# A change to a kernel

A Trainium2 kernel in raw Bass. Each change is traced through the code before it is run; then its result is given, and at the end why.

## The inputs

The reference program's inputs, by name, type and shape:

~~~text
L0_attn_hidden_states: float32 [2, 1024, 256]
L0_attn_Wq: float32 [256, 256]
L0_attn_Wk: float32 [256, 256]
L0_attn_Wv: float32 [256, 256]
L0_attn_Wo: float32 [256, 256]
L0_attn_splat_positions: float32 [16, 8, 16]
L0_attn_splat_directions: float32 [16, 8, 16]
L0_attn_splat_log_scales: float32 [16, 8]
L0_attn_splat_log_amplitudes: float32 [16, 8]
L0_attn_directional_strength: float32 []
L0_attn_position_sensitivity: float32 []
L0_attn_gsa_strength: float32 []
L0_ffn_gate_w: float32 [256, 768]
L0_ffn_up_w: float32 [256, 768]
L0_ffn_down_w: float32 [768, 256]
L0_ffn_gate_scale: float32 [768]
L0_ffn_up_scale: float32 [768]
L0_ffn_down_scale: float32 [256]
L1_attn_memory: float32 [256, 128]
L1_attn_Wq: float32 [1024, 256]
L1_attn_Wk: float32 [1024, 128]
L1_attn_Wv: float32 [1024, 128]
L1_attn_Wo: float32 [256, 1024]
L1_attn_log_beta: float32 [8]
L1_attn_g_state: float32 [256]
L1_attn_b_state: float32 [256]
L1_attn_g_mem: float32 [128]
L1_attn_b_mem: float32 [128]
L1_ffn_ln1_w: float32 [256]
L1_ffn_ln2_w: float32 [256]
L1_ffn_kv_d_w: float32 [256, 64]
L1_ffn_q_d_w: float32 [256, 64]
L1_ffn_k_u_w: float32 [64, 128]
L1_ffn_v_u_w: float32 [64, 256]
L1_ffn_q_u_w: float32 [64, 128]
L1_ffn_rope_k_w: float32 [256, 128]
L1_ffn_rope_q_w: float32 [64, 128]
L1_ffn_o_w: float32 [256, 256]
L1_ffn_sh_gate: float32 [256, 128]
L1_ffn_sh_up: float32 [256, 128]
L1_ffn_sh_down: float32 [128, 256]
L1_ffn_r_gate: float32 [7, 256, 128]
L1_ffn_r_up: float32 [7, 256, 128]
L1_ffn_r_down: float32 [7, 128, 256]
L1_ffn_router_w: float32 [256, 7]
L1_ffn_router_b: float32 [7]
~~~

## The kernel

This version passes the check below. Parts that the changes do not touch are left out, as marked.

~~~python
from collections import deque
from contextlib import ExitStack, contextmanager
from itertools import islice
import numpy as np
import concourse.bass as bass
from concourse import mybir
F32 = mybir.dt.float32
F32R = mybir.dt.float32r
BF16 = mybir.dt.bfloat16
U32 = mybir.dt.uint32
ALU = mybir.AluOpType
ACT = mybir.ActivationFunctionType
X_AXIS = mybir.AxisListType.X
P = 128
B, S, D = 2, 1024, 256
T = B * S
NT = T // P
DC = D // P
# ... lines 19 to 33 left out
class Kernel:
    def __init__(self, nc, ctx, ins, out):
        self.nc, self.ctx, self.ins, self.out = nc, ctx, ins, out
# ... lines 37 to 52 left out
    def sems(self, names):
        return [self.sem(n) for n in names.split()]
    def sb(self, name, shape, dt=F32):
        self.n += 1
        return self.scopes[-1].enter_context(self.nc.sbuf_tensor(f"{name}_{self.n}", shape, dt))
# ... lines 58 to 73 left out
class Stage:
# ... lines 75 to 83 left out
    def sp(self, e):
        pass
# ... lines 86 to 123 left out
        by = k.mask_by[:].rearrange("p a s n -> p (a s) n")
# ... lines 125 to 153 left out
class FirstNorm(Stage):
# ... lines 155 to 160 left out
            self.xn = [k.sb("xn", [P, D]) for _ in range(2)]
            self.pt = [k.ps("pt", [P, DC, P]) for _ in range(2)]
# ... lines 163 to 167 left out
    def sp(self, e):
        k = self.k
        e.dma_start(k.x[:, 0:NT // 2], k.ins["x_a"]).then_inc(self.x_loaded, 16)
        e.dma_start(k.x[:, NT // 2:], k.ins["x_b"]).then_inc(self.x_loaded, 16)
        e.dma_start(self.wv[:], k.ins["wv0"]).then_inc(self.wv_loaded, 16)
        for n, (tile, name) in enumerate(zip(self.rounding.raw, ("gate_w", "up_w", "down_w"))):
            e.dma_start(tile[:], k.ins[name]).then_inc(self.rounding.loaded, 16)
            if n == 0:
                for weight, source in self.rest.weights():
                    e.dma_start(weight[:], k.ins[source]).then_inc(self.rest.loaded, 16)
        w = self.rounding
        for tile, name in ((w.gs, "gate_s"), (w.us, "up_s"), (w.dsc, "down_s")):
            e.dma_start(tile[:], k.ins[name]).then_inc(w.scales_loaded, 16)
# ... lines 181 to 242 left out
class QueriesAndKeys(Stage):
# ... lines 244 to 270 left out
    def sp(self, e):
        k = self.k
        for n in range(self.ROUNDS):
            i, s = n // 2, n % 2
            scratch, cols = (k.rec_q, k.rec_k)[s], slice((i % 2) * 512, (i % 2) * 512 + 512)
            for c in range(DC):
                e.wait_ge(self.lo_made, 2 * n + c + 1)
                for r, t in ((0, self.hi), (HD, self.lo)):
                    h0 = (i // 2) * H + c * 8
                    e.dma_start(scratch[h0:h0 + 8, r:r + HD, cols], f32(t[s][c][:])).then_inc(self.sent[2 * s + c], 16)
            e.wait_ge(self.f_steps, 6 * (n + 1))
            for r in range(4):
                h0 = (i // 2) * H
                e.dma_start(scratch[h0:h0 + H, 2 * HD + r * NS:2 * HD + (r + 1) * NS, cols],
                            f32(self.fs[s][r][:])).then_inc(self.f_sent[s], 16)
# ... lines 286 to 429 left out
        self.gs, self.us, self.dsc = k.sb("gs", [P, FC]), k.sb("us", [P, FC]), k.sb("dsc", [P, D])
        self.loaded, self.scales_loaded, self.steps = k.sems("loaded scales_loaded steps")
# ... lines 432 to 468 left out
class SwiGLU(Stage):
# ... lines 470 to 479 left out
            self.py = [k.ps("py", [P, D]) for _ in range(2)]
# ... lines 481 to 485 left out
        self.gate_in, self.up_in, self.silu_made, self.fused, self.fh_made, self.fl_made, self.down_in, self.scaled, self.added = k.sems(
            "gate_in up_in silu_made fused fh_made fl_made down_in scaled added")
# ... lines 488 to 521 left out
    def sp(self, e):
        self.first.send(e)
# ... lines 524 to 577 left out
    def pool(self, e):
        k = self.k
        for n in range(NT):
# ... lines 581 to 583 left out
            e.tensor_tensor(k.x[:, n, :], k.x[:, n, :], self.y[n % 2][:], ALU.add).then_inc(self.added, 1)
class Together(Stage):
# ... lines 586 to 599 left out
    def sp(self, e):
        for part in self.parts:
            part.sp(e)
# ... lines 603 to 605 left out
class AttentionOperands:
    def __init__(self, k, kinds, scope, early):
# ... lines 608 to 617 left out
        self.loaded = [k.sem("loaded") for _ in range(3)]
# ... lines 619 to 629 left out
    def load(self, k, e, g):
        p = g % 3
        for w, (_, tile, at, first) in enumerate(self.of):
            u, q, keys = self.head(g, w), self.qs[p][:, tile, :], self.ks[p][:, tile, :]
            for t, r, src, n in ((q, 0, k.rec_q, 32), (q, 32, k.rec_q, 16), (keys, 0, k.rec_k, 16), (keys, 16, k.rec_k, 32)):
                e.dma_start(f32(t[at + r:at + r + n, :]), src[u, first:first + n, :]).then_inc(self.loaded[p], 16)
class AttentionStart(Stage):
# ... lines 637 to 645 left out
    def sp(self, e):
        t = self.t
        self.records.wait_stored(e)
        for p in range(t.early):
            e.wait_ge(self.made, 2 * (p + 1))
            t.load(self.k, e, p)
# ... lines 652 to 684 left out
class FirstMaxima:
    def __init__(self, k):
# ... lines 687 to 689 left out
        self.x_in, self.x_read, self.steps, self.whole, self.sent = k.sems("x_in x_read steps whole sent")
        self.px = None
    def product(self, e, n):
        if n:
            e.wait_ge(self.x_read, n)
        else:
            e.wait_ge(self.ops.loaded[0], 16 * self.ops.PARTS)
# ... lines 697 to 704 left out
    def row(self, e):
# ... lines 706 to 709 left out
        e.tensor_tensor(most[:, 0, 3::-2, :], most[:, 0, 3::-2, :], most[:, 0, 0:3:2, :],
                        ALU.subtract).then_inc(self.whole, 1)
# ... lines 712 to 730 left out
class Attention(Stage):
# ... lines 732 to 734 left out
    def __init__(self, k, operands, t, records, begun=None):
        self.k, self.ops, self.t, self.records = k, operands, t, records
        self.begun, self.before = begun, 0 if begun is None else 1
        self.order = self.ORDERS[operands.nk]
        self.vals, self.heads = k.vals, k.heads
        (self.x_in, self.x_read, self.max_whole, self.max_steps, self.row_sent, self.scored, self.exp_made, self.cut,
         self.summed, self.po_read, self.rec_steps, self.head_out) = k.sems(
            "x_in x_read max_whole max_steps row_sent scored exp_made cut summed po_read rec_steps head_out")
        self.place_made = k.sem("place_made")
        self.loaded = operands.loaded
# ... lines 745 to 765 left out
    def schedule(self):
        groups, n = self.ops.groups, len(self.blocks)
        if self.begun is None:
# ... lines 769 to 771 left out
        for g in range(groups):
            ahead = self.maxima(g + 1) if g + 1 < groups else iter(())
# ... lines 774 to 777 left out
            for what in self.order if g else self.first():
# ... lines 779 to 781 left out
                elif what == "m":
                    yield from islice(ahead, 1)
# ... lines 784 to 821 left out
    def sp(self, e):
        k, tl, t = self.k, self.ops, self.t
        for what, g, _, _ in self.units:
            if what == "load":
                if g < 3:
                    e.wait_ge(self.place_made, 2 * (g + 1 - tl.early))
                else:
                    e.wait_ge(self.scored, 48 * (g - 2))
                if g == tl.groups // B:
                    self.records.wait_stored(e)
                tl.load(k, e, g)
# ... lines 833 to 838 stand in the diff
            e.wait_ge(self.begun.sent, 16)
        e.wait_ge(self.row_sent, 16 * (tl.groups - self.before))
    def places(self, g, what, arg):
        at = self.units.index((what, g, None, arg))
        return sum(u[0] in ("max", "rows", "turn") for u in self.units[:at + 1])
    def pe(self, e):
        k, tl, ops = self.k, self.t, self.ops
        places, scores, maxed, std_place = 0, 0, -1, {}
        for what, g, w, arg in self.units:
# ... lines 848 to 851 left out
            if what == "max":
                if g > maxed:
                    e.wait_ge(self.loaded[p], 16 * ops.PARTS * (g // 3 + 1))
# ... lines 855 to 868 left out
            elif what == "scores":
# ... lines 870 to 873 left out
                if scores % 48 == 0:
                    if g or self.begun is None:
                        e.wait_ge(self.row_sent, 16 * (g + 1 - self.before))
                    else:
                        e.wait_ge(self.begun.sent, 16)
# ... lines 879 to 881 left out
                e.matmul(tl.pss[scores % 3][:, 512 - width:512], ops.ks[p][at:at + STACK + 1, tile, j * P:(j + 1) * P],
                         ops.qs[p][at:at + STACK + 1, tile, q1 - width:q1], start=fresh, stop=True,
                         skip_group_check=not fresh).then_inc(self.scored, 1)
# ... lines 885 to 906 left out
    def act(self, e):
        tl, n = self.t, len(self.blocks)
        scores = 0
        for what, g, w, arg in self.units:
            if what == "scores":
                width, _ = self.width(arg)
                e.wait_ge(self.scored, scores + 1)
# ... lines 914 to 923 left out
    def dve(self, e):
        tl = self.t
        places, turns, rec, most_steps = 0, 0, Steps(self.rec_steps), Steps(self.max_steps)
        for what, g, w, arg in self.units:
# ... lines 928 to 933 left out
            elif what == "rows":
# ... lines 935 to 937 left out
                if self.ops.nk == 2:
                    most_steps(least)
                    e.wait_ge(self.max_steps, most_steps.n)
                    e.tensor_tensor(most[:, 0, 3::-2, :], most[:, 0, 3::-2, :], most[:, 0, 0:3:2, :],
                                    ALU.subtract).then_inc(self.max_whole, 1)
# ... lines 943 to 990 left out
class OutputAndMemory(Stage):
    def __init__(self, k):
# ... lines 993 to 999 stand in the diff
            self.wq, self.wo = (k.sb(n, [P, HH, D]) for n in ("wq", "wo"))
            self.wk, self.wv = (k.sb(n, [P, HH, P]) for n in ("wk", "wv"))
# ... lines 1002 to 1005 left out
            self.pk, self.pv = k.ps("pk", [P, NM]), k.ps("pv", [P, NM])
            self.pa = [[k.ps("pa", [P, 2, D]) for _ in range(3)]]
# ... lines 1008 to 1026 stand in the diff
            e.wait_ge(self.o_made, t + 1)
            if t >= 3:
                e.wait_ge(self.added, t - 2)
            for c in range(DC):
                x = e.transpose(self.py[t % 3][:, 0, c * P:(c + 1) * P], self.o[t % 4][:, c * P:(c + 1) * P], k.ident[:])
            x.then_inc(self.turned, 1)
        def keys(h):
            if h:
                e.wait_ge(self.kt_made, h)
# ... lines 1036 to 1042 stand in the diff
                turn(t + 1)
            e.wait_ge(self.ot_made, t + 1)
            products(e, self.py[t % 3][:, 1], [(self.ot[t % 4][:, c, :], self.w[:, c, :])
                                               for c in range(DC)]).then_inc(self.y_in, 1)
        e.wait_ge(self.mem_normed, MC)
# ... lines 1048 to 1050 left out
        e.wait_ge(self.loaded, 128)
        e.wait_ge(self.mt_made, 1)
        e.wait_ge(self.added, NT)
# ... lines 1054 to 1068 left out
    def act(self, e):
        k = self.k
        for t in range(NT):
            if t == 12:
                e.wait_ge(self.mem_var, 1)
                half_root(k, e, self.mm.var).then_inc(self.mem_root, 1)
                e.wait_ge(self.loaded, 128)
                e.activation(self.beta[:], self.beta[:], ACT.Exp).then_inc(self.beta_made, 1)
            e.wait_ge(self.turned, t + 1)
            if t >= 4:
                e.wait_ge(self.y_in, t - 3)
            e.activation(self.ot[t % 4][:], self.py[t % 3][:, 0].rearrange("p (c q) -> p c q", c=DC),
                         ACT.Copy).then_inc(self.ot_made, 1)
        e.wait_ge(self.beta_halved, 1)
# ... lines 1083 to 1098 left out
        half_root(k, e, k.hop_scale).then_inc(self.h_roots, 1)
        half_root(k, e, k.rms).then_inc(self.h_roots, 1)
    def dve(self, e):
        k = self.k
        mem, of_x, of_h = Steps(self.mem_steps), Steps(self.x_steps), Steps(self.h_steps)
        for t in range(NT):
            if t == 8:
                e.wait_ge(self.loaded, 128)
                self.mm.start(e, self.mem, mem, range(MC))
                self.mm.finish(e, mem, self.mem_var)
            if t == 14:
                e.wait_ge(self.mem_root, 1)
                mem(e.reciprocal(self.mm.var[:], self.mm.var[:]))
                e.wait_ge(self.beta_made, 1)
                e.tensor_scalar(self.beta[:], self.beta[:], 0.5, None, ALU.mult).then_inc(self.beta_halved, 1)
                e.wait_ge(self.mem_steps, mem.n)
                for m in range(MC):
                    e.tensor_scalar(self.mn[:, m, :], self.mem[:, m, :], self.mm.mean[:, m:m + 1], self.mm.var[:, m:m + 1],
                                    ALU.subtract, ALU.mult).then_inc(self.mem_normed, 1)
            e.wait_ge(self.y_in, t + 1)
            e.tensor_tensor(k.x[:, t, :], k.x[:, t, :], self.py[t % 3][:, 1], ALU.add).then_inc(self.added, 1)
            if t:
                e.wait_ge(self.added, t)
# ... lines 1122 to 1124 left out
        e.wait_ge(self.added, NT)
# ... lines 1126 to 1137 left out
        for h in range(HH):
            for t in (2 * h, 2 * h + 1):
                e.tensor_scalar(k.h[:, t, :], k.x[:, t, :], self.mx.mean[:, t:t + 1], self.mx.var[:, t:t + 1],
                                ALU.subtract, ALU.mult).then_inc(self.h_made, 1)
# ... lines 1142 to 1149 left out
        of_h(e.tensor_copy(k.hop_mean[:], mean[:]))
        of_h(e.tensor_tensor(mean[:], mean[:], mean[:], ALU.mult))
        of_h(e.tensor_copy(k.hop_scale[:], var[:]))
        e.wait_ge(self.h_steps, of_h.n)
        e.tensor_tensor(k.rms[:], mean[:], var[:], ALU.add).then_inc(self.h_squares, 1)
        for n, root in enumerate((k.hop_scale, k.rms)):
            e.wait_ge(self.h_roots, n + 1)
            of_h(e.reciprocal(root[:], root[:]))
    def pool(self, e):
        for t in range(NT):
            if t >= 4:
                e.wait_ge(self.turned, t - 3)
            e.tensor_copy(self.o[t % 4][:].rearrange("p (h d) -> p h d", h=H),
                          self.heads[:, t // QT * H:(t // QT + 1) * H, t % QT, :]).then_inc(self.o_made, 1)
class Hopfield(Stage):
# ... lines 1165 to 1173 left out
                 26: [(22, 0), (22, 1)], 27: [(23, 0)]}
    def __init__(self, k):
        self.k = k
# ... lines 1177 to 1183 stand in the diff
            self.sw = [k.sb("sw", [P, 2, HH, NM]) for _ in range(self.CHAINS + 1)]
            self.ra, self.rp = [k.sb("ra", [P, NM, 2]) for _ in range(7)], [k.sb("rp", [P, NM, 2]) for _ in range(6)]
            self.top = [k.sb("top", [P, 16, 8]) for _ in chains]
# ... lines 1187 to 1190 left out
            self.tau = [k.sb("tau", [P, 16]) for _ in range(3)]
            self.m2, self.root, self.rec = ([k.sb(n, [P, w, 16]) for w in (1, 2)] for n in "m2 root rec".split())
            self.inv, self.w, self.y = (k.sb(n, [P, 2, 16]) for n in "inv w y".split())
# ... lines 1194 to 1203 stand in the diff
            "least_made first_made joint_made first_asked joint_asked first_root joint_root move_made next_move_made")
        self.summed, self.spread_made, self.pool_steps = k.sems("summed spread_made pool_steps")
    def tile(self, g, i):
        return 2 * (g % 4 + 4 * (g // 12)) + i
# ... lines 1208 to 1233 left out
        return [[] for _ in range(self.PAIRS + 1)]
    def view(self, g, q):
# ... lines 1236 to 1245 stand in the diff
        def turn(g, q):
            n = 8 * g + q
            e.wait_ge(self.cut_made, n + 1)
            if n >= 2:
                e.wait_ge(self.wt_made, n - 1)
            if q < 2 and self.begins(g + 4):
                e.wait_ge(self.xt_made, self.tile(g + 4, q) + 1)
            for h in range(2):
                for c in range(2):
                    x = e.transpose(self.pt[n % 2][:, 2 * h + c, :], self.view(g, q)[:, h, c * P:(c + 1) * P], k.ident[:])
            x.then_inc(self.turned, 1)
        def scores(g, i, half):
            n, step = 4 * g + 2 * i + half, g // 4 % 3
            if n >= 2:
                e.wait_ge(self.s_made, n - 1)
            if step:
                e.wait_ge(self.wt_made, 8 * (g - 4) + 4 * i + 2 * half + 2)
            else:
                e.wait_ge(self.xt_made, 2 * (g % 4 + 4 * (g // 12)) + i + 1)
            rhs = k.again if step else k.to_scores
            for h in range(4):
                for c in range(2):
                    lhsT = self.turned_view(g - 4, i, 4 * half + h, c) if step else self.xt[g % 4][:, i, c, :]
                    x = e.matmul(self.pss[n % 2][:, h, :], lhsT, rhs[:, 4 * half + h, c, :], start=c == 0, stop=c == 1)
            x.then_inc(self.scored, 1)
        def result(g, i, h):
# ... lines 1272 to 1276 left out
                x = e.matmul(self.pz[i][:], self.turned_view(g, i, h, c), k.to_out[:, h, c, :],
                             start=(h, c) == (0, 0), stop=(h, c) == (HH - 1, 1))
            if h == HH - 1:
                x.then_inc(self.y_in, 1)
        def state(g, i):
            n = self.tile(g, i)
            e.wait_ge(self.xn_made, n + 1)
            if n >= 2:
                e.wait_ge(self.xt_made, n - 1)
            if g >= 4:
                e.wait_ge(self.wt_made, 8 * (g - 4))
            for c in range(DC):
                x = e.transpose(self.pt[i][:, c, :], self.xn[n % 2][:, c * P:(c + 1) * P], k.ident[:])
            x.then_inc(self.state_in, 1)
        for i in range(2):
            state(0, i)
        for beat in range(-1, self.n + 3):
            results, q = self.results(beat), 0
            for what in self.PE_ORDER:
# ... lines 1296 to 1304 left out
                elif what == "x":
                    if self.begins(beat + 2):
                        for i in range(2):
                            state(beat + 2, i)
                elif beat + 1 < self.n:
                    scores(beat + 1, *divmod("abcd".index(what), 2))
    def act(self, e):
        e.drain()
        ra = 0
        def relus(g, r, q, n):
            self.wait_negated(e, g, r)
            if n >= 7:
                e.wait_ge(self.ra_read, n - 6)
# ... lines 1318 to 1320 left out
            x.then_inc(self.ra_made, 1)
# ... lines 1322 to 1328 left out
        def square(g, q):
            n = 8 * g + q
            e.wait_ge(self.turned, n + 1)
            e.activation(self.view(g, q).rearrange("p h n -> p (h n)"), self.pt[n % 2][:].rearrange("p a t -> p (a t)"),
                         ACT.Square).then_inc(self.wt_made, 1)
        def scores(g, i, half):
            n = 4 * g + 2 * i + half
            e.wait_ge(self.scored, n + 1)
            if self.ends(g - 5):
                e.wait_ge(self.y_in, self.tile(g - 5, i) + 1)
            e.activation(self.sw[g % 5][:, i, 4 * half:4 * half + 4, :], self.pss[n % 2][:], ACT.Copy).then_inc(self.s_made, 1)
        def cut(g, q):
# ... lines 1341 to 1344 left out
            x.then_inc(self.cut_made, 1)
# ... lines 1346 to 1372 left out
    def pool(self, e):
        e.drain()
        k = self.k
        e.memset(self.carry[:], 1.0).then_inc(self.consts, 1)
        for n in range(8):
            e.memset(self.share[:, n:n + 1], -1.0 / (n + 1)).then_inc(self.consts, 1)
            e.memset(self.spread[:, n:n + 1], (n + 1) ** -0.5).then_inc(self.consts, 1)
        e.wait_ge(self.consts, 17)
        e.memset(self.carry[:].rearrange("p (h n) -> p h n", n=8)[:, :, 0], 0.0).then_inc(self.consts, 1)
        rp, taus = 0, 0
        def state(g):
            for i in range(2):
                n = self.tile(g, i)
                if n >= 2:
                    e.wait_ge(self.state_in, n - 1)
                e.tensor_scalar(self.xn[n % 2][:], k.h[:, n, :], k.hop_mean[:, n:n + 1], k.hop_scale[:, n:n + 1],
                                ALU.subtract, ALU.mult).then_inc(self.xn_made, 1)
        def most(g, r):
            nonlocal rp, taus
            self.wait_negated(e, g, r)
            e.tensor_scalar(self.tau[r][:], self.negated(g, r), -1.0, 0.0, ALU.mult, ALU.add).then_inc(self.tau_made, 1)
# ... lines 1394 to 1398 left out
            e.wait_ge(self.tau_made, taus)
            for q in range(self.BY_ACT, self.PAIRS):
                if rp >= 6:
                    e.wait_ge(self.rp_read, rp - 5)
# ... lines 1403 to 1405 left out
                x.then_inc(self.rp_made, 1)
                rp += 1
        def spread(g):
            e.wait_ge(self.summed, g + 1)
            e.tensor_tensor(self.sums[:], self.sums[:], self.share[:].unsqueeze(1).to_broadcast([P, 16, 8]),
                            ALU.mult).then_inc(self.pool_steps, 1)
# ... lines 1412 to 1418 stand in the diff
                most(rounds[2], 2)
            if 1 <= beat <= self.n:
                spread(beat - 1)
            if 1 in rounds:
                most(rounds[1], 1)
            if self.begins(beat + 1):
                state(beat + 1)
            if 0 in rounds:
                most(rounds[0], 0)
    def start(self, e, g):
        e.wait_ge(self.top_made, 16 * (g + 1))
# ... lines 1430 to 1435 left out
    def first_step(self, e, g, step, read_a, read_p):
# ... lines 1437 to 1441 left out
        e.wait_ge(self.ra_read, read_a)
        e.wait_ge(self.rp_read, read_p)
# ... lines 1444 to 1455 left out
        at = step(e.tensor_tensor(root, z, root, ALU.subtract))
# ... lines 1457 to 1462 left out
    def joint_step(self, e, beat, step, read_a, read_p):
# ... lines 1464 to 1472 left out
        e.wait_ge(self.ra_read, read_a)
        e.wait_ge(self.rp_read, read_p)
# ... lines 1475 to 1489 left out
        at = step(e.tensor_tensor(y, z_old, z, ALU.subtract))
# ... lines 1491 to 1521 left out
    def dve(self, e):
        e.drain()
# ... lines 1524 to 1530 stand in the diff
                pass
        def moments(g, r, between):
            st = self.st[(g + 1 + r) % 2][:, r]
            pool, act = range(self.BY_ACT, self.PAIRS), range(self.BY_ACT)
            for q in [*pool, *act] if r != 1 else [*act, *pool]:
                if q < self.BY_ACT:
                    e.wait_ge(self.ra_made, self.bn_a + 1)
                    e.bn_stats(st[:, q, :], self.ra[self.bn_a % 7][:].rearrange("p n h -> p (n h)")).then_inc(self.ra_read, 1)
                    self.bn_a += 1
                else:
                    e.wait_ge(self.rp_made, self.bn_p + 1)
                    e.bn_stats(st[:, q, :], self.rp[self.bn_p % 6][:].rearrange("p n h -> p (n h)")).then_inc(self.rp_read, 1)
# ... lines 1543 to 1546 left out
        def largest(g, i, half, between):
            n = 4 * g + 2 * i + half
            e.wait_ge(self.s_made, n + 1)
            for h in range(4 * half, 4 * half + 4):
                e.max(self.top[g % 4][:, 8 * i + h, :], self.sw[g % 5][:, i, h, :]).then_inc(self.top_made, 1)
                next(between, None)
        def state(g, i):
            n = self.tile(g, i)
            e.wait_ge(self.state_in, n + 1)
# ... lines 1556 to 1563 stand in the diff
            e.wait_ge(self.y_in, n + 1)
            e.tensor_tensor(k.x[:, n, :], k.x[:, n, :], self.pz[i][:], ALU.add).then_inc(self.y_out, 1)
        for i in range(2):
            state(0, i)
        late = iter(())
        for beat in self.beats():
# ... lines 1570 to 1583 left out
            if w is not None:
                largest(w, 0, 0, joint)
            if self.begins(beat + 1):
                for i in range(2):
                    state(beat + 1, i)
            if w is not None:
# ... lines 1590 to 1596 left out
            if w is not None:
# ... lines 1598 to 1601 left out
class LatentProjections(Stage):
    PARTS = ((0, 0), (1, 0), (0, 1), (1, 1))
    stores_go_on = True
    def __init__(self, k, operands, place):
# ... lines 1606 to 1610 left out
        with k.scope():
# ... lines 1612 to 1615 left out
            self.xn = [k.sb("xn", [P, D]) for _ in range(8)]
# ... lines 1617 to 1619 left out
            self.pt = [k.ps("pt", [P, DC, P]) for _ in range(2)]
# ... lines 1621 to 1623 left out
        (self.ln_loaded, self.wd_loaded, self.w_loaded, self.rope_loaded, self.hi_made, self.lo_made, self.xn_by_dve,
         self.xn_by_act, self.turned, self.xh_made, self.xl_made, self.vals_clear, self.cleared, self.down, self.dh_made,
         self.dl_made, self.a_in, self.b_in, self.ta_made, self.tb_made, self.summed, self.th_made, self.tl_made,
         self.v_in, self.v_out) = k.sems(
            "ln_loaded wd_loaded w_loaded rope_loaded hi_made lo_made xn_by_dve xn_by_act turned xh_made xl_made vals_clear "
# ... lines 1629 to 1632 left out
    def sp(self, e):
        k, ops = self.k, self.operands
        e.dma_start(self.ln1[:], k.ins["ln1_w"]).then_inc(self.ln_loaded, 16)
        for n, src, _ in self.names:
            e.dma_start(self.raw[n][:], k.ins[src]).then_inc(self.wd_loaded if n == "wd" else self.w_loaded, 16)
        for tile, src in ((self.cos, "rope_cos"), (self.sin, "rope_sin")):
            e.dma_start(tile[:], k.ins[src][:, 0:S]).then_inc(self.rope_loaded, 16)
        for i in range(NB):
            for n, (s, c) in enumerate(self.PARTS):
                scratch, h0 = (k.rec_q, k.rec_k)[s], (i // 2) * H + c * 8
                e.wait_ge(self.tl_made, 4 * i + n + 1)
                for r, t in ((0, self.th), (HD, self.tl)):
                    e.dma_start(scratch[h0:h0 + 8, r:r + HD, (i % 2) * 512:(i % 2) * 512 + 512],
                                f32(t[n])).then_inc(self.sent[n], 16)
            if i == 1:
                for n in range(4):
                    e.wait_ge(self.sent[n], 64)
                e.wait_ge(self.cleared, 2)
                ops.load(k, e, 0)
        for g in range(1, ops.early):
            e.wait_ge(self.cleared, 2 * (g + 1))
            ops.load(k, e, g)
# ... lines 1655 to 1657 left out
    def pe(self, e):
        k, hi, lo = self.k, self.hi, self.lo
        def turn(t):
# ... lines 1661 to 1668 left out
            x.then_inc(self.turned, 1)
# ... lines 1670 to 1722 left out
    def act(self, e):
        k = self.k
        def high(t):
            i, ts = t // 4, slice(t % 4 * P, (t % 4 + 1) * P)
            e.wait_ge(self.turned, t + 1)
# ... lines 1728 to 1732 left out
        def norm(t):
            if t >= 8:
                e.wait_ge(self.turned, t - 7)
            e.activation(self.xn[t % 8][:], k.h[:, t, :], ACT.Copy, scale=k.rms[:, t:t + 1]).then_inc(self.xn_by_act, 1)
# ... lines 1737 to 1760 left out
        e.wait_ge(self.w_loaded, 16 * (len(self.names) - 1))
# ... lines 1762 to 1787 left out
    def dve(self, e):
        k = self.k
        def low(t):
            i, ts = t // 4, slice(t % 4 * P, (t % 4 + 1) * P)
            e.wait_ge(self.xh_made, DC * (t + 1))
            for c in range(DC):
                e.scalar_tensor_tensor(self.xl[i % 2][:, c, ts], self.pt[t % 2][:, c, :], self.ln1[:, c:c + 1],
                                       f32(self.xh[i % 2][:, c, ts]), ALU.mult, ALU.subtract).then_inc(self.xl_made, 1)
        def latents(i):
            e.wait_ge(self.dh_made, i + 1)
            e.tensor_tensor(self.dl[i % 2][:], self.pd[:], f32(self.dh[i % 2][:]), ALU.subtract).then_inc(self.dl_made, 1)
        def turned(i, n):
# ... lines 1800 to 1807 left out
        def rest(i, n):
            m = 4 * i + n
            e.wait_ge(self.th_made, m + 1)
            e.scalar_tensor_tensor(self.tl[n], self.ta[m % 2][:], 1.0 if self.PARTS[n][0] else HD ** -0.5,
                                   f32(self.th[n]), ALU.mult, ALU.subtract).then_inc(self.tl_made, 1)
        for t in range(4):
            e.tensor_scalar(self.xn[t][:], k.h[:, t, :], k.rms[:, t:t + 1], None, ALU.mult).then_inc(self.xn_by_dve, 1)
# ... lines 1815 to 1817 left out
        for m, (n, _, _) in enumerate(self.names):
            e.wait_ge(self.hi_made, m + 1)
            e.tensor_tensor(self.lo[n][:], self.raw[n][:], f32(self.hi[n][:]), ALU.subtract).then_inc(self.lo_made, 1)
# ... lines 1821 to 1860 left out
class OutputAndExperts(Stage):
    TURN, LOGITS = 9, 11
    def __init__(self, k):
# ... lines 1864 to 1866 left out
        with k.scope():
# ... lines 1868 to 1874 left out
            self.xn = [k.sb("xn", [P, D]) for _ in range(8)]
# ... lines 1876 to 1883 left out
            with k.scope():
# ... lines 1885 to 1887 left out
                self.pt = [k.ps("pt", [P, DC, P]) for _ in range(2)]
# ... lines 1889 to 1891 left out
            self.py = [k.ps("py", [P, D]) for _ in range(4)]
        (self.wo_loaded, self.small_loaded, self.loaded, self.dw_loaded, self.o_made, self.o_turned, self.ot_made,
         self.o_in, self.added, self.stats, self.var_made, self.squares, self.root_made, self.rms_made, self.xn_made,
         self.turned, self.xh_made, self.xl_made, self.xs_made, self.logits_in, self.logits_out, self.hi_made,
         self.lo_made, self.steps, self.sig_made, self.gate_in, self.up_in, self.silu_made, self.fused, self.h_added,
         self.y_in, self.y_read, self.dh_made, self.dl_made, self.zh_made, self.zl_made, self.shared) = k.sems(
            "wo_loaded small_loaded loaded dw_loaded o_made o_turned ot_made o_in added stats var_made squares root_made "
            "rms_made xn_made turned xh_made xl_made xs_made logits_in logits_out hi_made lo_made steps sig_made gate_in "
            "up_in silu_made fused h_added y_in y_read dh_made dl_made zh_made zl_made shared")
    def sp(self, e):
        k = self.k
        e.dma_start(self.wo[:], k.ins["lat_o"]).then_inc(self.wo_loaded, 16)
        for tile, name in ((self.ln2, "ln2_w"), (self.rb, "router_b"), (self.rw, "router_w")):
            e.dma_start(tile[:], k.ins[name]).then_inc(self.small_loaded, 16)
        for tile, name in ((self.g, "moe_gate"), (self.u, "moe_up")):
            e.dma_start(tile[:], k.ins[name]).then_inc(self.loaded, 16)
        e.dma_start(self.dw[:], k.ins["moe_down"]).then_inc(self.dw_loaded, 16)
    def steps_before(self):
        return range(NT + self.LOGITS)
    def pe(self, e):
        k = self.k
        def turn(t):
            e.wait_ge(self.o_made, t + 1)
            if t >= 4:
                e.wait_ge(self.added, t - 3)
# ... lines 1917 to 1923 stand in the diff
            t = u
            if t + 2 < NT:
# ... lines 1926 to 1931 stand in the diff
            if 0 <= t < NT:
                e.wait_ge(self.xn_made, t + 1)
                if t >= 2:
                    e.wait_ge(self.xl_made, DC * (t - 1))
                for c in range(DC):
                    x = e.transpose(self.pt[t % 2][:, c, :], self.xn[t % 8][:, c * P:(c + 1) * P], k.ident[:])
                x.then_inc(self.turned, 1)
# ... lines 1939 to 1947 left out
        e.wait_ge(self.added, NT)
        e.wait_ge(self.xl_made, DC * NT)
        e.wait_ge(self.logits_out, NT)
        def down(m):
# ... lines 1952 to 1956 left out
            for t in range(4):
# ... lines 1958 to 1960 left out
                products(e, self.py[t][:], [(zh[:, ts], self.dh[:, n, :]), (zh[:, ts], self.dl[:, n, :]),
                                            (zl[:, ts], self.dh[:, n, :])]).then_inc(self.y_in, 1)
# ... lines 1963 to 1979 left out
    def act(self, e):
        k = self.k
        for u in self.steps_before():
            t = u
            if t < NT:
# ... lines 1985 to 1987 left out
                e.activation(self.ot[t % 4][:], self.po[t % 4][:, 0].rearrange("p (c q) -> p c q", c=DC),
                             ACT.Copy).then_inc(self.ot_made, 1)
# ... lines 1990 to 1993 left out
            if 0 <= b < NT // 4 and u % 4 == 3:
                e.wait_ge(self.rms_made, b + 1)
                for t in range(4 * b, 4 * b + 4):
                    if t >= 8:
                        e.wait_ge(self.turned, t - 7)
                    e.activation(self.xn[t % 8][:], k.h[:, t, :], ACT.Copy, scale=k.rms[:, t:t + 1]).then_inc(self.xn_made, 1)
            t = u - self.TURN
            if 0 <= t < NT:
                if t == 0:
                    e.wait_ge(self.small_loaded, 48)
                e.wait_ge(self.turned, t + 1)
                for c in range(DC):
                    e.activation(self.xh[:, c, t * P:(t + 1) * P], self.pt[t % 2][:, c, :], ACT.Copy,
                                 scale=self.ln2[:, c:c + 1]).then_inc(self.xh_made, 1)
            if u == 5 or u == 8:
                e.wait_ge(self.loaded, 32)
# ... lines 2010 to 2016 left out
        for m in range(NB * NE):
# ... lines 2018 to 2023 left out
            if m >= 3:
                e.wait_ge(self.y_in, 4 * (m - 2))
# ... lines 2026 to 2059 left out
    def dve(self, e):
# ... lines 2061 to 2066 left out
        for u in self.steps_before():
            t = u
            if t < NT:
                e.wait_ge(self.o_in, t + 1)
                e.tensor_tensor(k.h[:, t, :], k.h[:, t, :], self.po[t % 4][:, 1], ALU.add).then_inc(self.added, 1)
            t = u - 1
            if 0 <= t < NT:
                e.wait_ge(self.added, t + 1)
# ... lines 2075 to 2086 left out
            if 0 <= t < NT:
                e.wait_ge(self.xh_made, DC * (t + 1))
                for c in range(DC):
                    e.scalar_tensor_tensor(self.xl[:, c, t * P:(t + 1) * P], self.pt[t % 2][:, c, :], self.ln2[:, c:c + 1],
                                           f32(self.xh[:, c, t * P:(t + 1) * P]), ALU.mult,
                                           ALU.subtract).then_inc(self.xl_made, 1)
# ... lines 2093 to 2099 left out
        def down(m):
            i, n = m // NE, m % NE
            for t in range(4):
                u = 4 * i + t
                col = self.wts[:, u, n - 1:n] if n else self.total[:, u:u + 1]
                e.wait_ge(self.y_in, 4 * m + t + 1)
# ... lines 2106 to 2131 left out
    def pool(self, e):
        k = self.k
        for t in range(NT):
            e.tensor_copy(self.o[t][:].rearrange("p (h d) -> p h d", h=H),
                          self.heads[:, t // QT * H:(t // QT + 1) * H, t % QT, :]).then_inc(self.o_made, 1)
        for m, (lo, raw, hi) in enumerate(((self.gl, self.g, self.gh), (self.ul, self.u, self.uh))):
            e.wait_ge(self.hi_made, m + 1)
            for n in range(NE):
                w = slice(n * P, (n + 1) * P)
                e.tensor_tensor(lo[:, :, w], raw[:, :, w], f32(hi[:, :, w]), ALU.subtract).then_inc(self.lo_made, 1)
# ... lines 2142 to 2147 left out
        def low(m):
            e.wait_ge(self.zh_made, m + 1)
            if m >= 3:
                e.wait_ge(self.y_in, 4 * (m - 2))
            e.tensor_tensor(self.zl[m % 3][:], self.hz[m % 3][:], f32(self.zh[m % 3][:]), ALU.subtract).then_inc(self.zl_made, 1)
        def add(t):
            e.tensor_tensor(k.x[:, t, :], k.x[:, t, :], k.h[:, t, :], ALU.add).then_inc(self.h_added, 1)
        def low_down(n):
            e.tensor_tensor(self.dl[:, n, :], self.dw[:, n, :], f32(self.dh[:, n, :]), ALU.subtract).then_inc(self.dl_made, 1)
# ... lines 2157 to 2159 left out
        e.wait_ge(self.added, NT)
# ... lines 2161 to 2174 left out
class Store(Stage):
    def __init__(self, k):
        self.k, self.stored = k, k.sem("stored")
    def sp(self, e):
# ... lines 2179 to 2188 stand in the diff
    k.hop_mean, k.hop_scale, k.rms = k.sb("hop_mean", [P, NT]), k.sb("hop_scale", [P, NT]), k.sb("rms", [P, NT])
    out = [Constants(k)]
    with ExitStack() as kept:
        with k.scope():
            k.blend = k.sb("blend", [P, 4, 4])
            opening = FirstMaxima(k)
            with ExitStack() as held:
                with k.scope():
# ... lines 2197 to 2201 left out
                        out += [FirstNorm(k, rest, weights), rest]
                    operands = AttentionOperands(k, ["std", "gsa"], held, 2)
                    opening.ops = operands
# ... lines 2205 to 2210 stand in the diff
            k.again, k.to_out = (k.sb_right(kept, n, [P, HH, 2, NM], F32) for n in ("again", "to_out"))
            through = k.used()
            last = OutputAndMemory(k)
# ... lines 2214 to 2228 left out
def two_layer_kernel(nc, ins, out):
    with ExitStack() as ctx:
        k = Kernel(nc, ctx, ins, out)
# ... lines 2232 to 2253 left out
        def sync(e):
            for n, stage in enumerate(todo):
                if stage.stores_go_on:
                    e.sem_inc(k.stage_end, 1)
                stage.sp(e)
# ... lines 2259 to 2266 left out
def layout(a):
# ... lines 2268 to 2278 left out
    o["wv0"], o["wo0"] = rows(f["L0_attn_Wv"].T), rows(f["L0_attn_Wo"].T)
    pos, dirs = f["L0_attn_splat_positions"], f["L0_attn_splat_directions"]
    for name, t in (("splat_pos", pos), ("splat_dir", dirs), ("neg_half", None)):
        m = np.zeros((D, H * NS), np.float32)
        for h in range(H):
            m[h * HD:(h + 1) * HD, h * NS:(h + 1) * NS] = -0.5 if t is None else t[h].T
# ... lines 2285 to 2333 left out
def kernel(**inputs):
# ... lines 2335 to 2338 left out
    ins = {n: nc.dram_tensor("in_" + n, a.shape, mybir.dt.from_np(a.dtype), kind="ExternalInput").ap()
# ... lines 2340 to 2344 left out
~~~

## The check

Each version is built for the chip and then run in the instruction-level simulator with its race detector on. The run must end, and the outputs must be finite and agree with the reference within bounds. A version can fail by a data race, a semaphore race, a deadlock, NaN or inf, wrong values, a read of memory that it has not written, or a refusal by the build. The simulator fills memory that was never written with NaN and refuses most reads of bytes that still belong to an earlier tile.

## Change 1, to the kernel above

~~~diff
--- before.py
+++ after.py
@@ -833,6 +833,8 @@
             elif what == "rows":
                 e.wait_ge(self.x_read, self.places(g, "rows", None))
                 e.dma_start(rows_of(tl, g), f32(t.rows[g % 2][:])).then_inc(self.row_sent, 16)
+        if self.begun is not None:
+            e.dma_start(k.ahead[:], k.ins["wo0"]).then_inc(k.ahead_loaded, 16)
         for p in range(3):
             e.wait_ge(self.loaded[p], 16 * tl.PARTS * len(range(p, tl.groups, 3)))
         if self.begun is not None:
@@ -993,7 +995,7 @@
         self.k = k
         self.heads = k.heads
         with k.scope():
-            self.w = k.sb("w", [P, DC, D])
+            self.w = k.ahead
             self.o = [k.sb("o", [P, D]) for _ in range(4)]
             self.ot = [k.sb("ot", [P, DC, P]) for _ in range(4)]
             self.mem = k.sb("mem", [P, MC, P])
@@ -1008,19 +1010,21 @@
             with k.scope():
                 self.py = [k.ps("py", [P, 2, D]) for _ in range(3)]
             self.pa.append([k.ps("pa", [P, 2, D]) for _ in range(3)])
-        (self.w_loaded, self.loaded, self.o_made, self.turned, self.ot_made, self.y_in, self.added, self.mem_steps,
+        (self.loaded, self.o_made, self.turned, self.ot_made, self.y_in, self.added, self.mem_steps,
          self.mem_var, self.mem_root, self.beta_made, self.beta_halved, self.mem_normed, self.mem_turned, self.mt_made,
          self.k_in, self.kt_made, self.vt_made, self.folded, self.a_out, self.c_out, self.x_steps, self.x_var,
          self.x_root, self.h_made, self.h_steps, self.h_squares, self.h_roots) = k.sems(
-            "w_loaded loaded o_made turned ot_made y_in added mem_steps mem_var mem_root beta_made beta_halved mem_normed "
+            "loaded o_made turned ot_made y_in added mem_steps mem_var mem_root beta_made beta_halved mem_normed "
             "mem_turned mt_made k_in kt_made vt_made folded a_out c_out x_steps x_var x_root h_made h_steps h_squares "
             "h_roots")
     def sp(self, e):
-        e.dma_start(self.w[:], self.k.ins["wo0"]).then_inc(self.w_loaded, 16)
         for tile, name in ((self.mem, "memory"), (self.gm, "g_mem"), (self.bm, "b_mem"), (self.beta, "log_beta"),
                            (self.wk, "hop_k"), (self.wv, "hop_v"), (self.wq, "hop_q"), (self.wo, "hop_o")):
             e.dma_start(tile[:], self.k.ins[name]).then_inc(self.loaded, 16)
+        e.dma_start(self.k.gs[:], self.k.ins["g_state"]).then_inc(self.k.state_loaded, 16)
+        e.dma_start(self.k.bs[:], self.k.ins["b_state"]).then_inc(self.k.state_loaded, 16)
         e.wait_ge(self.loaded, 128)
+        e.wait_ge(self.k.state_loaded, 32)
     def pe(self, e):
         k = self.k
         def turn(t):
@@ -1036,7 +1040,7 @@
                 e.wait_ge(self.vt_made, h)
             e.matmul(self.pk[:], self.wk[:, h, :], self.mt[:], start=True, stop=True)
             e.matmul(self.pv[:], self.wv[:, h, :], self.mt[:], start=True, stop=True).then_inc(self.k_in, 1)
-        e.wait_ge(self.w_loaded, 16)
+        e.wait_ge(k.ahead_loaded, 16)
         turn(0)
         for t in range(NT):
             if t + 1 < NT:
@@ -1177,7 +1181,6 @@
         self.n = self.CHAINS * self.GROUPS * self.STEPS
         chains = range(self.CHAINS)
         with k.scope():
-            self.gs, self.bs = k.sb("gs", [P, DC]), k.sb("bs", [P, DC])
             self.carry, self.share, self.spread = k.sb("carry", [P, 128]), k.sb("share", [P, 8]), k.sb("spread", [P, 8])
             self.xn = [k.sb("xn", [P, D]) for _ in range(2)]
             self.xt = [k.sb("xt", [P, 2, DC, P]) for _ in chains]
@@ -1194,10 +1197,10 @@
             self.pss = [k.ps("pss", [P, 4, NM]) for _ in range(2)]
             self.pt = [k.ps("pt", [P, 4, P]) for _ in range(2)]
             self.pz = [k.ps("pz", [P, D]) for _ in range(2)]
-        (self.loaded, self.consts, self.tau_made, self.xn_made, self.state_in, self.xt_made, self.scored, self.s_made, self.top_made,
+        (self.consts, self.tau_made, self.xn_made, self.state_in, self.xt_made, self.scored, self.s_made, self.top_made,
          self.ra_made, self.rp_made, self.ra_read, self.rp_read, self.cut_made, self.turned, self.wt_made,
          self.y_in, self.y_out, self.math) = k.sems(
-            "loaded consts tau_made xn_made state_in xt_made scored s_made top_made ra_made rp_made ra_read rp_read cut_made "
+            "consts tau_made xn_made state_in xt_made scored s_made top_made ra_made rp_made ra_read rp_read cut_made "
             "turned wt_made y_in y_out math")
         (self.least_made, self.first_made, self.joint_made, self.first_asked, self.joint_asked, self.first_root,
          self.joint_root, self.move_made, self.next_move_made) = k.sems(
@@ -1236,10 +1239,6 @@
         return self.sw[g % 5][:, q // 4, 2 * (q % 4):2 * (q % 4) + 2, :]
     def turned_view(self, g, i, h, c):
         return self.sw[g % 5][:, i, h, c * P:(c + 1) * P]
-    def sp(self, e):
-        e.dma_start(self.gs[:], self.k.ins["g_state"]).then_inc(self.loaded, 16)
-        e.dma_start(self.bs[:], self.k.ins["b_state"]).then_inc(self.loaded, 16)
-        e.wait_ge(self.loaded, 32)
     def pe(self, e):
         e.drain()
         k = self.k
@@ -1412,7 +1411,6 @@
             e.wait_ge(self.pool_steps, g + 1)
             e.tensor_tensor(self.sums[:], self.sums[:], self.spread[:].unsqueeze(1).to_broadcast([P, 16, 8]),
                             ALU.add).then_inc(self.spread_made, 1)
-        state(0)
         for beat in self.beats():
             rounds = {r: g for g, r in self.rounds(beat)}
             if 2 in rounds:
@@ -1524,7 +1522,11 @@
         k = self.k
         step = Steps(self.math)
         self.bn_a, self.bn_p = 0, 0
-        e.wait_ge(self.loaded, 32)
+        for i in range(2):
+            n = self.tile(0, i)
+            e.tensor_scalar(self.xn[n % 2][:], k.h[:, n, :], k.hop_mean[:, n:n + 1], k.hop_scale[:, n:n + 1],
+                            ALU.subtract, ALU.mult).then_inc(self.xn_made, 1)
+        e.wait_ge(k.state_loaded, 32)
         e.wait_ge(self.consts, 18)
         def finish(ops):
             for _ in ops:
@@ -1556,8 +1558,8 @@
             if g >= 12:
                 e.wait_ge(self.scored, 4 * (g - 11))
             for c in range(DC):
-                x = e.tensor_scalar(self.xt[g % 4][:, i, c, :], self.pt[i][:, c, :], self.gs[:, c:c + 1],
-                                    self.bs[:, c:c + 1], ALU.mult, ALU.add)
+                x = e.tensor_scalar(self.xt[g % 4][:, i, c, :], self.pt[i][:, c, :], k.gs[:, c:c + 1],
+                                    k.bs[:, c:c + 1], ALU.mult, ALU.add)
             x.then_inc(self.xt_made, 1)
         def result(g, i):
             n = self.tile(g, i)
@@ -1917,7 +1919,6 @@
             for c in range(DC):
                 x = e.transpose(self.po[t % 4][:, 0, c * P:(c + 1) * P], self.o[t][:, c * P:(c + 1) * P], k.ident[:])
             x.then_inc(self.o_turned, 1)
-        e.wait_ge(self.wo_loaded, 16)
         turn(0)
         turn(1)
         for u in self.steps_before():
@@ -1926,6 +1927,8 @@
                 turn(t + 2)
             if t < NT:
                 e.wait_ge(self.ot_made, t + 1)
+                if t == 0:
+                    e.wait_ge(self.wo_loaded, 16)
                 products(e, self.po[t % 4][:, 1], [(self.ot[t % 4][:, c, :], self.wo[:, c, :])
                                                    for c in range(DC)]).then_inc(self.o_in, 1)
             t = u - self.TURN
@@ -2179,10 +2182,12 @@
         e.dma_start(self.k.out, self.k.x[:]).then_inc(self.stored, 16)
         e.wait_ge(self.stored, 16)
 def stages(k):
+    k.ahead_loaded, k.state_loaded = k.sems("ahead_loaded state_loaded")
     first = k.used()
     k.rec_q = k.nc.dram_tensor("rec_q", [B * H, REC, S], F32, kind="Internal").ap()
     k.rec_k = k.nc.dram_tensor("rec_k", [B * H, REC, S], F32, kind="Internal").ap()
     k.x = k.sb("x", [P, NT, D])
+    k.gs, k.bs = k.sb("gs", [P, DC]), k.sb("bs", [P, DC])
     k.vals = k.sb("vals", [P, NT, H, 32])
     place = k.vals[:].rearrange("p t h d -> p (t h d)")
     k.h, half = place[:, 0:NT * D].rearrange("p (t d) -> p t d", t=NT), place[:, NT * D:]
@@ -2205,6 +2210,7 @@
                     start = AttentionStart(k, operands, rest)
                     out.append(Together(start, SwiGLU(k, weights, start, opening)))
                 k.heads = k.sb("heads", [P, B * H, QT, HD])
+                k.ahead = k.sb("ahead", [P, DC, D])
                 with k.scope():
                     out.append(Attention(k, operands, AttentionTiles(k, operands), rest, opening))
             k.to_scores = half.rearrange("p (h m n) -> p h m n", h=HH, m=2)
~~~

### Trace

1. Hunks in order.
 - Attention.sp, when `begun` is set: DMA of `wo0` into `k.ahead`, +16 on `k.ahead_loaded`.
 - OutputAndMemory: `self.w` becomes `k.ahead`; `w_loaded` and its DMA go; `g_state` and `b_state` load into `k.gs`/`k.bs`, +32 on `state_loaded`; PE waits `ahead_loaded` 16.
 - Hopfield: own `gs`/`bs`, `loaded` and `sp` go. Pool loses its opening `state(0)`. DVE makes `xn[0]` and `xn[1]` itself, incrementing `xn_made`, then waits `state_loaded` 32. `xt` scalars read `k.gs`, `k.bs`.
 - OutputAndExperts.pe: the `wo_loaded` wait moves from before `turn(0)` to the first product.
 - `stages`: two semaphores, `k.gs`, `k.bs` ([P,2] F32) and `k.ahead` ([P,2,256] F32, 2048 B per partition) are made.

2. Does the early `wo0` load reach its reader? The only printed write of `k.ahead` is the new DMA; the reader is `products(e, self.py[t % 3][:, 1], ... self.w[:, c, :])`, behind `e.wait_ge(k.ahead_loaded, 16)` on PE. One DMA gives 16, and the Trainium skill's DMA page says that the full 16 means all data landed. Attention.sp does not itself wait for it, but PE does, before the first use. Closed.

3. Is `k.ahead` still allocated in OutputAndMemory? It stands beside `k.heads`, which the same later stage reads as `self.heads`. It is outside the inner `with k.scope():` of `Attention`, and `last = OutputAndMemory(k)` is still inside the outer scope with `k.blend`. The lifetime covers both stages. The bytes may have belonged to SwiGLU; whether SP starts Attention after SwiGLU ended rests on lines 2232 to 2253 and 2259 to 2266, which are left out. Attention's own tiles take space in the same stage. Space moves 2048 B from OutputAndMemory into a time span that includes Attention; the total cannot be formed from the printed lines.

4. `k.gs` and `k.bs`: two DMAs to separate tiles allocated for the whole kernel, 2 x 16 = 32. OutputAndMemory.sp waits 32 and Hopfield's DVE waits 32. A wait for the whole total cannot pass on partial counts. The `tensor_scalar` operands remain [P,1] F32 slices beside PSUM `pt`, so legality is unchanged.

5. `wo_loaded` in OutputAndExperts: `turn(0)`, `turn(1)` and `turn(2)` read `self.o` and `k.ident` and write `po`; none reads `wo`. The first `self.wo` read is in `products` at t = 0, directly after the moved wait. Later trips follow on the same queue. Closed.

6. Hopfield's DVE writes: `xn[n % 2]` from `k.h`, `k.hop_mean`, `k.hop_scale`, all SBUF F32, an operation that Pool did before. `hop_scale` was last written by `of_h(e.reciprocal(root[:], root[:]))` on DVE in the preceding stage. Can the new read see stale data? `e.drain()` is first in this `dve`, and the PSUM page of the Trainium skill says that a drain waits until the engine is idle. That closes the same-engine hazard.

7. Deadlock? DVE issues tiles 0 and 1 before any wait. PE `state(0, 0)` needs `xn_made` 1, `state(0, 1)` needs 2. DVE then waits `state_loaded` 32 (already met) and `consts` 18, which Pool supplies: 1 + 16 + 1 = 18, with no dependence on DVE. No cycle there.

8. Does Pool now make the right tiles? Its loop calls `state(beat + 1)` where `begins(beat + 1)` holds. The former code made group 0 ahead of the loop, so the loop's first state is group 1, at beat 0: tile(1, 0) = 2, tile(1, 1) = 3. PE's matching call is `state(beat + 2)` at beat -1, group 1. Counts still add up: DVE gives 2, then Pool continues with 3, 4 and so on.

9. Count is not the only matter: `xn_made` now has two incrementing engines. Is Pool's first increment ordered after DVE's second? Pool for n = 2 has `e.wait_ge(self.state_in, n - 1)`, which is `state_in >= 1`. That first `state_in` comes from PE `state(0, 0)`, which waited only `e.wait_ge(self.xn_made, n + 1)` with n = 0, so `xn_made >= 1`. The chain is DVE tile 0, PE tile 0, Pool tile 2. DVE tile 1 is not in it.

10. Could something else hold Pool back until DVE tile 1 is done? Before the loop Pool does a drain, the `consts` memsets and a wait on its own `consts`. At beat 0 the code preceding `state(1)` is `most(rounds[2], 2)`, `spread` (only for beat >= 1) and `most(rounds[1], 1)`; no group precedes group 0, whose maxima depend on its scores, so later rounds have nothing to do at that beat (`beats` and `rounds` themselves are left out). No printed wait links Pool to DVE's second increment. Stage-end synchronisation lies before both.

11. Consequence: PE `state(0, 1)` waits `xn_made >= 2`. From 1, the value 2 can come from DVE's tile 1 or from Pool's tile 2. If Pool's came first, PE would transpose `xn[1]` before DVE had finished writing it. The overlap is unlikely in time, since DVE's second op directly follows the first on its queue, but no semaphore excludes it. The former code had Pool alone incrementing in its own order, so the increments could not swap. Elsewhere the kernel keeps such sources apart, as `xn_by_dve` and `xn_by_act`.

12. From Pool tile 3 on, `state_in >= 2` implies `xn_made >= 2` was seen by PE, so the ambiguity is limited to the wait for 2. On the memory side, Pool's write of `xn[0]` for tile 2 follows PE's read of tile 0 through `state_in`, so that buffer is safe.

13. The loads, lifetimes and moved waits show no fault in the printed lines. The remaining weakness is the wait for `xn_made >= 2`, which unordered increments from DVE and Pool can both meet. A race detector follows ordering, not likely timing, so a semaphore race is expected there; the unordered read of `xn[1]` is its consequence. The forecast is a semaphore race in Hopfield's opening.

Verdict before the run: it fails with a semaphore race (chance of passing: 13 in 100).

### Result

The version failed with a semaphore race.

~~~text
SemaphoreRace: Pool (I-25413) increments semaphore 171:rec_steps_231 from 2 to 3 and is not ordered after PE (I-5509)'s wait for it >= 2, which can be met by DVE (I-20429) (incremented it to 2) and also by this update: on hardware the wait may pass after either.
~~~

## Trying a fix

Steps 9 to 11 found it: semaphore 171 is xn_made under an earlier name, likely through reuse. DVE's increment to 2 is tile 1, Pool's from 2 to 3 is tile 2, and PE's wait for 2 is state(0, 1). Pool's state_in >= 1 orders it after neither.

~~~diff
--- before.py
+++ after.py
@@ -1384,5 +1384,5 @@
                 n = self.tile(g, i)
                 if n >= 2:
-                    e.wait_ge(self.state_in, n - 1)
+                    e.wait_ge(self.state_in, max(n - 1, 2))
                 e.tensor_scalar(self.xn[n % 2][:], k.h[:, n, :], k.hop_mean[:, n:n + 1], k.hop_scale[:, n:n + 1],
                                 ALU.subtract, ALU.mult).then_inc(self.xn_made, 1)
~~~

Pool's tile 2 now waits for state_in 2, which PE gives only after its wait for xn_made 2, so Pool's increment is ordered after that wait. Only n = 2 changes. PE reaches state_in 2 from DVE's two tiles alone, so no cycle arises. No count or space changes. The remaining risk is a second fault hidden behind the first, such as the early wo0 load or the left-out handling of semaphores between stages. Chance of passing: 85 in 100.

The patched version passed the check.

The run confirms that ordering Pool's tile 2 behind PE's tile 1 closes the race, and no second fault showed; the patched version was not run on a chip. The patch cures the fault and keeps the whole change. It gives up one overlap: Pool's tile 2 can no longer run beside PE's transposes of tile 1. The moved loads passed along with it, but no run tested those hunks alone.

## Why change 1 failed

The message reports an increment that is not ordered after the wait it could meet. The rule behind it: a second increment that could also meet a wait must be ordered after that wait, or after the increments that the wait counted. Before the change Pool alone incremented, in program order. A chip could be harmed: the page "Trainium Architecture — The Big Picture" of the Trainium skill says that the engines run in parallel and synchronise only through semaphores, so PE could transpose `xn[1]` before DVE has written it; such an ordering is not run.

The trace in hindsight. The forecast was right. Step 9 decided it, with steps 10 and 11.

Step 12 leaves out a consequence of the ambiguous wait for 2. If DVE's tile 1 is late, Pool's tile 2 makes 2, PE passes, `state_in` reaches 2, and Pool's tile 3 makes 3. So Pool's tile 3 can write `xn[1]` beside DVE. The patch closes this too, since PE then reaches `state_in` 2 only after both DVE tiles.

Step 10 leaned on the left-out `beats` and `rounds`; the message confirms that Pool's increment was not ordered after PE's wait for 2. Step 3 left space and stage synchronisation open; the patched version keeps that placement, so the simulator check accepts it.

To carry over. When part of a loop's work moves to another engine but keeps its semaphore, check for each wait value whether any increment of the other engine could supply it first. Follow the guard of that increment back to see which of the moved operations it really covers.
